# Attention output scaling moved from VectorE to ScalarE, with the residual add, store and load schedule and the expert low-weight preparation rearranged

A Trainium2 kernel in raw Bass, reviewed for correctness before it was run.

## The reference

~~~python
import numpy as np
import jax
import jax.numpy as jnp
def _softmax(x, axis=-1):
    return jax.nn.softmax(x, axis=axis)
def _gelu(x):
    return jax.nn.gelu(x, approximate=True)
def _silu(x):
    return jax.nn.silu(x)
def _sigmoid(x):
    return jax.nn.sigmoid(x)
def _layernorm(x, axis=-1, eps=1e-5):
    m = jnp.mean(x, axis=axis, keepdims=True)
    v = jnp.var(x, axis=axis, keepdims=True)
    return (x - m) / jnp.sqrt(v + eps)
def _scatter_add(tgt, idx, src, axis=0):
    return tgt.at[idx].add(src)
def _segment_sum(src, seg, n):
    return jax.ops.segment_sum(src, seg, n)
kernel_name = 'mk_metaformer_d1_conv_nchw512_0ce8b9'
def setup_inputs(seed: int = 0):
    np.random.seed(seed)
    _w = jnp.asarray
    def _rec_inputs():
        import jax
        import jax.numpy as jnp
        _gk = jax.random.key(seed)
        x = -0.0005207 + 1.001 * jax.random.normal(jax.random.fold_in(_gk, 1), (1, 512, 64, 64), jnp.float32)
        return x
    x = _rec_inputs()
    def _L0_conv_setup():
        import jax, jax.numpy as jnp
        import numpy as np
        B, C, H, W = (1, 512, 64, 64)
        HEADS, DH = (4, 128)
        SCALE = DH ** (-0.5)
        def rel_to_abs(x):
            b, h, l, _ = x.shape
            x = jnp.pad(x, ((0, 0), (0, 0), (0, 0), (0, 1)))
            flat = x.reshape(b, h, l * 2 * l)
            flat = jnp.pad(flat, ((0, 0), (0, 0), (0, l - 1)))
            return flat.reshape(b, h, l + 1, 2 * l - 1)[:, :, :l, l - 1:]
        def relative_logits_1d(q, rel_k):
            b, heads, hh, ww, d = q.shape
            logits = jnp.einsum('bhxyd,rd->bhxyr', q, rel_k)
            logits = logits.reshape(b, heads * hh, ww, 2 * ww - 1)
            logits = rel_to_abs(logits).reshape(b, heads, hh, ww, ww)
            return jnp.broadcast_to(logits[:, :, :, None], (b, heads, hh, hh, ww, ww))
        def rel_pos_bias(q, rel_height, rel_width):
            b = q.shape[0]
            q2 = q.reshape(b, HEADS, H, W, DH)
            lw = relative_logits_1d(q2, rel_width)
            lw = lw.transpose(0, 1, 2, 4, 3, 5).reshape(b, HEADS, H * W, H * W)
            qt = q2.transpose(0, 1, 3, 2, 4)
            lh = relative_logits_1d(qt, rel_height)
            lh = lh.transpose(0, 1, 4, 2, 5, 3).reshape(b, HEADS, H * W, H * W)
            return lw + lh
        key = jax.random.key(seed)
        k1, k2, k3, k4 = jax.random.split(key, 4)
        fmap = jax.random.normal(k1, (B, C, H, W), jnp.float32)
        w_qkv = jax.random.normal(k2, (3 * HEADS * DH, C), jnp.float32) * C ** (-0.5)
        rel_height = jax.random.normal(k3, (2 * H - 1, DH), jnp.float32) * SCALE
        rel_width = jax.random.normal(k4, (2 * W - 1, DH), jnp.float32) * SCALE
        return {'fmap': fmap, 'w_qkv': w_qkv, 'rel_height': rel_height, 'rel_width': rel_width}
    _L0_conv_all = _L0_conv_setup()
    _L0_conv_in = {k: v for k, v in _L0_conv_all.items() if k in ('w_qkv', 'rel_height', 'rel_width', )}
    del _L0_conv_all
    def _L0_ffn_setup():
        import jax, jax.numpy as jnp
        import numpy as np
        BINS = jnp.array([-1.5, -1.0, -0.5, 0.0, 0.5, 1.0, 1.5], dtype=jnp.float32)
        N_BINS = BINS.shape[0] + 1
        INDEX = 0
        key = jax.random.key(seed)
        k1, k2 = jax.random.split(key)
        x = jax.random.normal(k1, (8, 4096, 512), dtype=jnp.float32)
        W = jax.random.normal(k2, (N_BINS, 512, 512), dtype=jnp.float32) * 0.02
        return {'x': x, 'W': W}
    _L0_ffn_all = _L0_ffn_setup()
    _L0_ffn_in = {k: v for k, v in _L0_ffn_all.items() if k in ('W', )}
    del _L0_ffn_all
    return {
        "x": x,
        "L0_conv_w_qkv": _L0_conv_in["w_qkv"],
        "L0_conv_rel_height": _L0_conv_in["rel_height"],
        "L0_conv_rel_width": _L0_conv_in["rel_width"],
        "L0_ffn_W": _L0_ffn_in["W"],
    }
def reference(x, L0_conv_w_qkv, L0_conv_rel_height, L0_conv_rel_width, L0_ffn_W):
    import jax
    import jax.numpy as jnp
    def _L0_conv_ref(fmap, w_qkv, rel_height, rel_width):
        import jax, jax.numpy as jnp
        import numpy as np
        B, C, H, W = (1, 512, 64, 64)
        HEADS, DH = (4, 128)
        SCALE = DH ** (-0.5)
        def rel_to_abs(x):
            b, h, l, _ = x.shape
            x = jnp.pad(x, ((0, 0), (0, 0), (0, 0), (0, 1)))
            flat = x.reshape(b, h, l * 2 * l)
            flat = jnp.pad(flat, ((0, 0), (0, 0), (0, l - 1)))
            return flat.reshape(b, h, l + 1, 2 * l - 1)[:, :, :l, l - 1:]
        def relative_logits_1d(q, rel_k):
            b, heads, hh, ww, d = q.shape
            logits = jnp.einsum('bhxyd,rd->bhxyr', q, rel_k)
            logits = logits.reshape(b, heads * hh, ww, 2 * ww - 1)
            logits = rel_to_abs(logits).reshape(b, heads, hh, ww, ww)
            return jnp.broadcast_to(logits[:, :, :, None], (b, heads, hh, hh, ww, ww))
        def rel_pos_bias(q, rel_height, rel_width):
            b = q.shape[0]
            q2 = q.reshape(b, HEADS, H, W, DH)
            lw = relative_logits_1d(q2, rel_width)
            lw = lw.transpose(0, 1, 2, 4, 3, 5).reshape(b, HEADS, H * W, H * W)
            qt = q2.transpose(0, 1, 3, 2, 4)
            lh = relative_logits_1d(qt, rel_height)
            lh = lh.transpose(0, 1, 4, 2, 5, 3).reshape(b, HEADS, H * W, H * W)
            return lw + lh
        b = fmap.shape[0]
        qkv = jnp.einsum('oc,bchw->bohw', w_qkv, fmap)
        q, k, v = jnp.split(qkv, 3, axis=1)
        def to_heads(t):
            return t.reshape(b, HEADS, DH, H * W).transpose(0, 1, 3, 2)
        q, k, v = map(to_heads, (q, k, v))
        q = q * SCALE
        sim = jnp.einsum('bhid,bhjd->bhij', q, k)
        sim = sim + rel_pos_bias(q, rel_height, rel_width)
        attn = jax.nn.softmax(sim, axis=-1)
        out = jnp.einsum('bhij,bhjd->bhid', attn, v)
        return out.transpose(0, 1, 3, 2).reshape(b, HEADS * DH, H, W)
    def _L0_ffn_ref(x, W):
        import jax, jax.numpy as jnp
        import numpy as np
        BINS = jnp.array([-1.5, -1.0, -0.5, 0.0, 0.5, 1.0, 1.5], dtype=jnp.float32)
        N_BINS = BINS.shape[0] + 1
        INDEX = 0
        y = x[..., INDEX]
        mem = jnp.sum(y[..., None] > BINS, axis=-1)
        B, T, D = x.shape
        xf = x.reshape(B * T, D)
        memf = mem.reshape(B * T)
        out = jnp.zeros((B * T, W.shape[-1]), dtype=x.dtype)
        for k in range(N_BINS):
            sel = (memf == k)[:, None].astype(x.dtype)
            out = out + sel * (xf @ W[k])
        return out.reshape(B, T, W.shape[-1])
    def _gn(v, G=32, eps=1e-5):
        B_, C_, H_, W_ = v.shape
        g = v.reshape(B_, G, C_ // G, H_, W_)
        m = jnp.mean(g, axis=(2, 3, 4), keepdims=True)
        s = jnp.var(g, axis=(2, 3, 4), keepdims=True)
        return ((g - m) / jnp.sqrt(s + eps)).reshape(v.shape)
    def _ln_c(v, eps=1e-6):
        m = jnp.mean(v, axis=1, keepdims=True)
        s = jnp.var(v, axis=1, keepdims=True)
        return (v - m) / jnp.sqrt(s + eps)
    def _ln_t(v, eps=1e-5):
        m = jnp.mean(v, axis=-1, keepdims=True)
        s = jnp.var(v, axis=-1, keepdims=True)
        return (v - m) / jnp.sqrt(s + eps)
    def _to_tokens(v):
        B_, C_, H_, W_ = v.shape
        return v.reshape(B_, C_, H_ * W_).transpose(0, 2, 1)
    def _from_tokens(t, like):
        B_, C_, H_, W_ = like.shape
        return t.transpose(0, 2, 1).reshape(B_, C_, H_, W_)
    x = x + _L0_conv_ref(_ln_c(x), L0_conv_w_qkv, L0_conv_rel_height, L0_conv_rel_width)
    t = _to_tokens(x)
    t = t + _L0_ffn_ref(_ln_t(t), L0_ffn_W)
    x = _from_tokens(t, x)
    return x
_drawn_inputs = setup_inputs
def setup_inputs(seed=0):
    import zlib
    import numpy as np
    out = dict(_drawn_inputs(seed))
    spreads = {}
    factors = {}
    for name, (base, spread) in spreads.items():
        noise = np.random.default_rng([zlib.crc32(name.encode()), seed]).standard_normal(out[name].shape)
        drawn = base * np.exp(spread * noise) if base else spread * noise
        out[name] = jnp.asarray(drawn.astype(out[name].dtype))
    for name, factor in factors.items():
        out[name] = (out[name] * factor).astype(out[name].dtype)
    return out
~~~

## The kernel before

This version passed the check below.

Parts that the change does not touch are left out, as marked.

~~~python
from contextlib import ExitStack
import concourse.bass as bass
from concourse import mybir
from concourse.alu_op_type import AluOpType as ALU
P = 128
C = 512
CC = C // P
SIDE = 64
T = SIDE * SIDE
HEADS = 4
DH = C // HEADS
B = 512
NB = T // B
TPB = B // P
JT = T // P
BINS = 8
THRESHOLDS = [-1.5, -1.0, -0.5, 0.0, 0.5, 1.0, 1.5]
SCALE = DH ** -0.5
EPS_C = 1e-6
EPS_T = 1e-5
TILES = JT + BINS
LOG_P = P.bit_length() - 1
NORMED, PLACED, ROUTED = 6, 30, 34
REL = 2 * P
# ... lines 25 to 27 left out
ACT = mybir.ActivationFunctionType
AX = mybir.AxisListType
# ... lines 30 to 37 left out
def project(nc, sem, x_t, w_qkv_t, rel_t, ident_in, q_dram, k_dram, v_dram, rel_dram):
    OUTS = 3 * HEADS
    RING = 4
    PER = OUTS // RING
    NORM = 2 * TPB + 5 + TPB
    with ExitStack() as ctx:
        def sb(name, shape, dt=F32):
            return ctx.enter_context(nc.sbuf_tensor(name, shape, dt))
        def ps(name, cols=B):
            return ctx.enter_context(nc.psum_tensor(name, [P, cols], F32))
# ... lines 48 to 91 left out
        with nc.Block() as block:
# ... lines 93 to 201 left out
            def _(act):
# ... lines 203 to 244 left out
                act.wait_ge(small_loaded, 32)
                act.activation(rel_hi[:, :], rel_raw[:, :], ACT.Copy).then_inc(rel_hi_done, 1)
                for t in range(TPB):
                    norm_high(0, 0, t)
# ... lines 249 to 252 left out
            def _(dve):
# ... lines 254 to 262 left out
                def normalise(tb, p):
# ... lines 264 to 266 left out
                    dve.wait_ge(norm_step, n + 1)
                    dve.tensor_tensor(newton[:, :], rstd[:, :], rstd[:, :], ALU.mult).then_inc(norm_step, 1)
                    dve.wait_ge(norm_step, n + 2)
                    dve.scalar_tensor_tensor(out=newton[:, :], in0=mv[:, :, 1], scalar=EPS_C, in1=newton[:, :],
                                             op0=ALU.add, op1=ALU.mult).then_inc(norm_step, 1)
                    dve.wait_ge(norm_step, n + 3)
                    dve.tensor_scalar(newton[:, :], newton[:, :], -0.5, 1.5, ALU.mult, ALU.add).then_inc(norm_step, 1)
                    dve.wait_ge(norm_step, n + 4)
                    dve.tensor_tensor(rstd[:, :], rstd[:, :], newton[:, :], ALU.mult).then_inc(norm_step, 1)
                    dve.wait_ge(norm_step, n + 5)
                    for t in range(TPB):
                        dve.tensor_scalar(xn[:, t, :], x_in[p][:, t, :], mv[:, t, 0:1], rstd[:, t:t + 1],
                                          ALU.subtract, ALU.mult).then_inc(norm_step, 1)
                def norm_low(tb, p, t):
                    dve.wait_ge(x_hi_done, tb * TPB + t + 1)
# ... lines 282 to 290 left out
                def one(tb, p, more, more2):
                    for idx in range(OUTS):
# ... lines 293 to 297 left out
                        if more and idx >= OUTS - 1 - TPB and idx < OUTS - 1:
                            norm_low(tb + 1, 1 - p, idx - (OUTS - 1 - TPB))
                def low_w(i):
                    dve.wait_ge(w_hi_done, i + 1)
                    dve.tensor_tensor(w_lo[i][:, :, :], w_raw[i][:, :, :], f32(w_hi[i][:, :, :]), ALU.subtract) \
                       .then_inc(w_lo_done, 1)
                statistics(0, 0)
                normalise(0, 0)
# ... lines 306 to 313 left out
def attend(nc, sem, q_dram, k_dram, v_dram, rel_dram, x_t, h1_dram, stats, first, ident_in):
    NBLK = HEADS * NB
    CH = 1024
    CPT = T // CH
    STEPS = TPB * CPT
    JPC = CH // P
    POS = 4
    BANKS = 3
    AHEAD = BANKS - 1
    QUOTA = [0, 0, 0] + [4] * 7 + [2, 1, 1]
    FIRST = [sum(QUOTA[:s]) for s in range(len(QUOTA))]
    assert sum(QUOTA) == JT
    assert all(FIRST[2 * CPT + c] + AHEAD >= (c + 1) * JPC for c in range(CPT))
    START = 3
    OUT = len(QUOTA)
    with ExitStack() as ctx:
        def sb(name, shape, dt=F32):
            return ctx.enter_context(nc.sbuf_tensor(name, shape, dt))
# ... lines 332 to 350 left out
        score_ps = [ctx.enter_context(nc.psum_tensor(f"a_score{i}", [P, CH], F32)) for i in range(2)]
        pt_ps = [ctx.enter_context(nc.psum_tensor(f"a_pt{i}", [P, B], F32)) for i in range(BANKS)]
        o_ps = ctx.enter_context(nc.psum_tensor("a_o", [P, B], F32))
# ... lines 354 to 365 left out
        exp_done = sem("a_exp_done")
        turned = sem("a_turned")
        hi_done = sem("a_hi_done")
        lo_done = sem("a_lo_done")
        weighed = sem("a_weighed")
        o_copied = sem("a_o_copied")
        o_turned = sem("a_o_turned")
        total_done = sem("a_total_done")
        inv_done = sem("a_inv_done")
        o_done = sem("a_o_done")
        seen = sem("a_seen")
        stored = sem("a_stored")
        def rows(par, t):
            return rows01[par][t] if t < 2 else rows23[t - 2]
        def all_blocks(eng, one, tail):
            one(0, 0, 0)
            one(1, 1, 1)
            with eng.Fori(1, NBLK // 2) as m:
                one(m * 2, 0, 2)
                one(m * 2 + 1, 1, 2)
            tail(NBLK - 1, 1)
        with nc.Block() as block:
            @block.sync
            def _(sp):
                sp.sem_inc(biased, POS)
                sp.sem_inc(o_copied, 1)
                sp.sem_inc(o_turned, 1)
                sp.sem_inc(o_done, TPB)
                sp.sem_inc(stored, 16)
                def load_k(h, chunks, wait=True):
                    for c in chunks:
                        if wait:
                            sp.wait_ge(scored, h * NB * STEPS - CPT + c + 1)
                            own_wait(sp, passed)
                        sp.dma_start(f32(k_sb[:, :, c * CH:(c + 1) * CH]), k_dram[h, :, :, c * CH:(c + 1) * CH]) \
                          .then_inc(k_loaded[c], 16)
                def load_v(h, chunks, wait=True):
                    for c in chunks:
                        if wait:
                            sp.wait_ge(weighed, (h * NB - 1) * JT + (c + 1) * JPC)
                            own_wait(sp, passed)
                        sp.dma_start(f32(v_sb[:, :, c * CH:(c + 1) * CH]), v_dram[h, :, :, c * CH:(c + 1) * CH]) \
                          .then_inc(v_loaded[c], 16)
                def load_q(h, b, tiles, wait=True):
                    for t in tiles:
                        if wait:
                            sp.wait_ge(scored, (h * NB + b - 1) * STEPS + (t + 1) * CPT)
                            own_wait(sp, passed)
                        sp.dma_start(f32(q_sb[:, :, t * P:(t + 1) * P]), q_dram[h, :, :, bass.ds(b * B + t * P, P)]) \
                          .then_inc(q_loaded[t], 16)
                def load_bias(h, b, par, wait=True):
                    if wait:
                        sp.wait_ge(biased, (h * NB + b - 1) * STEPS + POS)
                        own_wait(sp, passed)
                    for xx in range(P // SIDE):
                        own = slice(xx * SIDE, (xx + 1) * SIDE)
                        src = rel_dram[h, bass.ds(b * B, B), :].rearrange("(k x y) r -> x y k r", x=P // SIDE, y=SIDE)[xx]
                        by_column = bass.AP(src.tensor, src.offset + (SIDE - 1),
                                            [[REL - 1, SIDE], [P * REL, TPB], [1, SIDE]])
                        sp.dma_start(lw[par][own, :, :], by_column).then_inc(bias_loaded[par], 16)
                        by_row = bass.AP(src.tensor, src.offset + (P + SIDE - 1 - xx) - b * (B // SIDE),
                                         [[REL, SIDE], [P * REL - P // SIDE, TPB], [1, SIDE]])
                        sp.dma_start(lh[par][own, :, :], by_row).then_inc(bias_loaded[par], 16)
                def place(dram, h, b):
                    return dram[bass.ds(b * B, B), bass.ds(h * DH, DH)].rearrange("(k p) d -> p k d", p=P)
                def store_out(h, b):
                    sp.wait_ge(o_done, (h * NB + b + 1) * TPB + TPB)
                    own_wait(sp, passed)
                    sp.dma_start(place(h1_dram, h, b), o_out[:, :, :]).then_inc(stored, 16)
                def load_x(h, b):
                    sp.dma_start(x_own[:, :, :], place(x_t, h, b)).then_inc(x_loaded, 16)
                load_q(0, 0, range(TPB), False)
                load_k(0, [0], False)
                load_bias(0, 0, 0, False)
                sp.dma_start(ident[:, :], ident_in).then_inc(const_loaded, 16)
                load_k(0, range(1, CPT), False)
                load_bias(0, 1, 1, False)
                load_v(0, range(CPT), False)
                load_x(0, 0)
                load_q(0, 1, range(TPB))
                def rest_of_head(h):
                    with sp.Fori(1, NB // 2) as i:
                        for u in range(2):
                            b = i * 2 + u
                            load_bias(h, b, u)
                            load_q(h, b, range(TPB - 1))
                            store_out(h, b - 2)
                            load_x(h, b - 1)
                            load_q(h, b, [TPB - 1])
                rest_of_head(0)
                with sp.Fori(1, HEADS) as h:
                    load_bias(h, 0, 0)
                    load_q(h, 0, range(TPB - 1))
                    load_k(h, range(2))
                    store_out(h - 1, NB - 2)
                    load_x(h - 1, NB - 1)
                    load_k(h, [2])
                    load_q(h, 0, [TPB - 1])
                    load_k(h, [3])
                    load_bias(h, 1, 1)
                    load_q(h, 1, [0])
                    load_v(h, [0])
                    load_q(h, 1, [1])
                    load_v(h, range(1, CPT))
                    load_q(h, 1, [2])
                    store_out(h - 1, NB - 1)
                    load_x(h, 0)
                    load_q(h, 1, [3])
                    rest_of_head(h)
                store_out(HEADS - 1, NB - 2)
                load_x(HEADS - 1, NB - 1)
                store_out(HEADS - 1, NB - 1)
                sp.wait_ge(stored, (NBLK + 1) * 16)
            @block.gpsimd
            def _(pool):
                def positions(n, par):
                    for s in range(STEPS):
                        t, c = divmod(s, CPT)
                        if s == 0:
                            pool.wait_ge(bias_loaded[par], 64 * (n // 2 + 1))
                        pool.wait_ge(biased, n * STEPS + s + 1)
                        own_wait(pool, passed)
                        rows_of = slice(c * (CH // SIDE), (c + 1) * (CH // SIDE))
                        pool.tensor_tensor(
                            pos[s % POS][:, :].rearrange("p (x y) -> p x y", y=SIDE),
                            lw[par][:, t, :].unsqueeze(1).to_broadcast([P, CH // SIDE, SIDE]),
                            lh[par][:, t, rows_of].unsqueeze(2).to_broadcast([P, CH // SIDE, SIDE]),
                            ALU.add).then_inc(pos_done, 1)
                with pool.Fori(0, NBLK // 2) as m:
                    for par in range(2):
                        positions(m * 2 + par, par)
            @block.tensor
            def _(pe):
                def score(n, par, s):
# ... lines 500 to 502 left out
                    if t == 0:
                        pe.wait_ge(k_loaded[c], 16 * (n // NB + 1))
                    pe.wait_ge(biased, n * STEPS + s - 1 + POS)
                    q = slice(t * P, (t + 1) * P)
                    for half in range(CH // B):
                        k = slice(c * CH + half * B, c * CH + (half + 1) * B)
                        out = score_ps[s % 2][:, half * B:(half + 1) * B]
                        mm = split_product(pe, out, q_sb[:, 0, q], q_sb[:, 1, q],
                                           k_sb[:, 0, k], k_sb[:, 1, k], True, True)
                    mm.then_inc(scored, 1)
                def turn(n, par, j):
                    g = n * JT + j
                    if j % JPC == 0:
                        pe.wait_ge(exp_done, n * STEPS + STEPS - CPT + j // JPC + 1)
                    if j == 0:
                        pe.wait_ge(o_done, (n + 1) * TPB)
                    if j >= BANKS:
                        pe.wait_ge(lo_done, g - BANKS + 1)
                    for t in range(TPB):
                        mm = pe.transpose(pt_ps[j % BANKS][:, t * P:(t + 1) * P], rows(par, t)[:, j * P:(j + 1) * P],
                                          ident[:, :])
                    mm.then_inc(turned, 1)
                def weigh(n, j):
                    g = n * JT + j
                    if j == 0:
                        pe.wait_ge(o_copied, n + 1)
                    if j % JPC == 0:
                        pe.wait_ge(v_loaded[j // JPC], 16 * (n // NB + 1))
                    pe.wait_ge(lo_done, g + 1)
                    split_product(pe, o_ps[:, :], v_sb[:, 0, j * P:(j + 1) * P], v_sb[:, 1, j * P:(j + 1) * P],
                                  p_hi[j % BANKS][:, :], p_lo[j % BANKS][:, :], j == 0, j == JT - 1).then_inc(weighed, 1)
                def turn_out(n):
                    pe.wait_ge(o_copied, n + 1 + 1)
                    for t in range(TPB):
                        mm = pe.transpose(turn_ps[:, t * P:(t + 1) * P], o_t[:, t * P:(t + 1) * P], ident[:, :])
                    mm.then_inc(o_turned, 1)
                def values(n, par, s):
                    if s == START - 1:
                        for j in range(AHEAD):
                            turn(n, par, j)
                    for j in range(FIRST[s], FIRST[s] + QUOTA[s]):
                        if j + AHEAD < JT:
                            turn(n, par, j + AHEAD)
                        weigh(n, j)
                def one(n, par, before):
                    for s in range(STEPS):
                        score(n, par, s)
# ... lines 550 to 560 left out
            def _(act):
# ... lines 562 to 566 left out
                                   accum_out=sums[par][:, t, c:c + 1]).then_inc(exp_done, 1)
                def high(n, j):
                    g = n * JT + j
                    act.wait_ge(turned, g + 1)
                    if j >= BANKS:
                        act.wait_ge(weighed, g - BANKS + 1)
                    act.activation(p_hi[j % BANKS][:, :], pt_ps[j % BANKS][:, :], ACT.Copy).then_inc(hi_done, 1)
                def copy_out(n):
                    act.wait_ge(weighed, (n + 1) * JT)
                    act.wait_ge(o_turned, n + 1)
                    act.activation(o_t[:, :], o_ps[:, :], ACT.Copy).then_inc(o_copied, 1)
                def highs(n, s):
                    if s == START - 1:
                        for j in range(AHEAD):
                            high(n, j)
                    for j in range(FIRST[s], FIRST[s] + QUOTA[s]):
                        if j + AHEAD < JT:
                            high(n, j + AHEAD)
                def last_tile(n, par, s):
                    chunks = {-1: [0, 1], START: [2], START + 1: [3]}.get(s, [])
                    for c in chunks:
                        exponent(n, par, TPB - 1, c)
                def one(n, par, before):
                    for s in range(-1, STEPS):
                        if before and s < OUT:
                            if s >= 0:
                                highs(n - 1, s)
                            last_tile(n - 1, 1 - par, s)
                        if before and s == OUT:
                            copy_out(n - 1)
                        if s >= CPT:
                            exponent(n, par, s // CPT - 1, s % CPT)
                def tail(n, par):
                    for s in range(-1, OUT):
                        if s >= 0:
                            highs(n, s)
                        last_tile(n, par, s)
                    copy_out(n)
                all_blocks(act, one, tail)
            @block.vector
            def _(dve):
                def bias(n, par, s):
                    t, c = divmod(s, CPT)
                    dve.wait_ge(pos_done, n * STEPS + s + 1)
                    dve.wait_ge(scored, n * STEPS + s + 1)
                    own_wait(dve, passed)
                    dve.tensor_tensor_reduce(
                        rows(par, t)[:, c * CH:(c + 1) * CH], score_ps[s % 2][:, :], pos[s % POS][:, :],
                        1.0, -3.0e38, ALU.add, ALU.max, tops[:, t, c:c + 1]).then_inc(biased, 1)
                def maximum(n, t):
                    dve.wait_ge(biased, n * STEPS + (t + 1) * CPT + POS)
                    dve.tensor_reduce(neg_top[:, t:t + 1], tops[:, t, :], AX.X, ALU.max, negate=True).then_inc(neg_done, 1)
                def low(n, j):
# ... lines 620 to 623 left out
                def lows(n, s):
                    if s == START - 1:
                        for j in range(AHEAD):
                            low(n, j)
                    for j in range(FIRST[s], FIRST[s] + QUOTA[s]):
                        if j + AHEAD < JT:
                            low(n, j + AHEAD)
                def denominators(n, par):
                    dve.wait_ge(exp_done, (n + 1) * STEPS)
                    dve.tensor_reduce(total[:, :], sums[par][:, :, :], AX.X, ALU.add).then_inc(total_done, 1)
                    dve.wait_ge(total_done, n + 1)
                    dve.reciprocal(inv[:, :], total[:, :]).then_inc(inv_done, 1)
                def scale_out(n):
                    dve.wait_ge(inv_done, n + 1)
                    dve.wait_ge(o_turned, n + 1 + 1)
                    dve.wait_ge(x_loaded, 16 * (n + 1))
                    dve.wait_ge(stored, 16 * (n + 1))
                    for t in range(TPB):
                        dve.scalar_tensor_tensor(out=o_out[:, t, :], in0=turn_ps[:, t * P:(t + 1) * P],
                                                 scalar=inv[:, t:t + 1], in1=x_own[:, t, :], op0=ALU.mult,
                                                 op1=ALU.add).then_inc(o_done, 1)
                def statistics(n):
                    dve.wait_ge(o_done, (n + 2) * TPB)
                    own_wait(dve, passed)
                    for t in range(TPB):
                        dve.bn_stats(stats[:, bass.ds(n * TPB + t, 1), :].rearrange("p t s -> p (t s)"),
                                     o_out[:, t, :]).then_inc(seen, 1)
                    dve.tensor_copy(first[:, bass.ds(n * TPB, TPB)], o_out[:, :, 0]).then_inc(seen, 1)
                def one(n, par, before):
                    for s in range(STEPS):
                        t, c = divmod(s, CPT)
                        bias(n, par, s)
                        if before and s < OUT:
                            lows(n - 1, s)
                        if c == CPT - 1:
                            maximum(n, t)
                        if before == 2 and s == START + 1:
                            statistics(n - 2)
                        if before and s == START + 2:
                            denominators(n - 1, 1 - par)
                        if before and s == OUT + 1:
                            scale_out(n - 1)
                def tail(n, par):
                    statistics(n - 1)
                    for s in range(OUT):
                        lows(n, s)
                    denominators(n, par)
                    scale_out(n)
                    statistics(n)
                all_blocks(dve, one, tail)
def bin_experts(nc, sem, h1_dram, stats, first, w_bins, steps_in, tri_in, ident_in, out):
    RING = 4
    assert TILES % RING == 0
    EARLY = 2
    with ExitStack() as ctx:
        def sb(name, shape, dt=F32):
            return ctx.enter_context(nc.sbuf_tensor(name, shape, dt))
# ... lines 681 to 724 left out
        count_ps = ctx.enter_context(nc.psum_tensor("f_count", [P, 2, BINS * JT], F32))
        slot_ps = ctx.enter_context(nc.psum_tensor("f_slot_ps", [P, TILES], F32))
        bank = [ctx.enter_context(nc.psum_tensor(f"f_bank{i}", [P, C], F32)) for i in range(2)]
        turn_ps = [ctx.enter_context(nc.psum_tensor(f"f_turn{i}", [P, C], F32)) for i in range(2)]
        passed = sem("f_passed")
        const_loaded = sem("f_const_loaded")
        set_done = sem("f_set_done")
        tri_done = sem("f_tri_done")
        w_loaded = [sem(f"f_w_loaded{k}") for k in range(BINS)]
        w_hi_done = sem("f_w_hi_done")
        w_lo_done = sem("f_w_lo_done")
        norm_stored = sem("f_norm_stored")
        stats_done = sem("f_stats_done")
        dev_done = sem("f_dev_done")
        route_step = sem("f_route_step")
        counted = sem("f_counted")
        bins_done = sem("f_bins_done")
        lanes_done = sem("f_lanes_done")
        numbered = sem("f_numbered")
        slots_filled = sem("f_slots_filled")
        slots_done = sem("f_slots_done")
        from_done = sem("f_from_done")
        gathered = [sem(f"f_gathered{i}") for i in range(RING)]
        xf_done = sem("f_xf_done")
        turned = sem("f_turned")
        hi_done = sem("f_hi_done")
        lo_done = sem("f_lo_done")
        product_done = sem("f_product_done")
        res_done = sem("f_res_done")
        scattered = [sem(f"f_scattered{i}") for i in range(RING)]
        def low_w(eng, k):
            eng.wait_ge(w_hi_done, k + 1)
            eng.tensor_tensor(w_rest[:, k, :, :].bitcast(F32R), w_rest[:, k, :, :], f32(w_hi[:, k, :, :]), ALU.subtract) \
               .then_inc(w_lo_done, 1)
        def all_tiles(eng, one):
            for j in range(2 * RING):
                one(j, j % RING)
            with eng.Fori(2, TILES // RING - 1) as m:
                for i in range(RING):
                    one(m * RING + i, i, True, True)
            for i in range(RING):
                one(TILES - RING + i, i)
        with nc.Block() as block:
# ... lines 768 to 779 left out
            @block.gpsimd
            def _(pool):
                for i in range(2):
                    pool.memset(upto[i][:, :, 0:JT], 0.0).then_inc(set_done, 1)
                    pool.memset(ends[i][:, 0:BINS], 0.0).then_inc(set_done, 1)
                pool.memset(eps[:, :], EPS_T).then_inc(set_done, 1)
                pool.memset(above[:, 0, :], 1.0).then_inc(set_done, 1)
                pool.memset(above[:, BINS, :], 0.0).then_inc(set_done, 1)
                for k in range(EARLY):
                    low_w(pool, k)
                pool.wait_ge(route_step, PLACED + 1)
                pool.tensor_tensor(number_in_tile[:, :, :], in_tile[:, :, :],
                                   numbers.unsqueeze(2).to_broadcast([P, JT, TILES]), ALU.mult).then_inc(numbered, 1)
                pool.wait_ge(norm_stored, 16)
                def gather(j, i):
                    pool.wait_ge(from_done, j + 1)
                    own_wait(pool, passed)
                    pool.indirect_dma_start(h1[i][:, :], None, h1_dram, bass.IndirectOffsetOnAxis(from_row[i][:, :], 0)) \
                        .then_inc(gathered[i], 16)
                def scatter(j, i):
                    pool.indirect_dma_start(out, bass.IndirectOffsetOnAxis(to_row[i][:, :], 0), res[i][:, :], None,
                                            bounds_check=T - 1, oob_is_err=False).then_inc(scattered[i], 16)
                def one(j, i, before=False, after=False):
                    if before or j >= 1:
                        pool.wait_ge(res_done, j)
                        own_wait(pool, passed)
                        scatter(j - 1, (i - 1) % RING)
                    if after or j + RING - 1 < TILES:
# ... lines 808 to 810 left out
                all_tiles(pool, one)
                pool.wait_ge(res_done, TILES)
                scatter(TILES - 1, RING - 1)
                for i in range(RING):
                    pool.wait_ge(scattered[i], 16 * (TILES // RING))
            @block.tensor
            def _(pe):
                def turn(j, i):
# ... lines 819 to 822 left out
                    mm.then_inc(turned, 1)
                def one(j, i, before=False, after=False):
                    if after or j + 1 < TILES:
                        turn(j + 1, i + 1)
                    bin_no = pe.value_load(tile_bin[0:1, bass.ds(j, 1)], min_val=0, max_val=BINS - 1)
                    pe.wait_ge(w_lo_done, bin_no + 1)
                    pe.wait_ge(lo_done, j + 1)
                    if before or j >= 2:
# ... lines 831 to 852 left out
            def _(act):
                def high(j, i, before=False, after=False):
                    act.wait_ge(turned, j + 1)
                    if before or j >= 2:
                        act.wait_ge(product_done, j - 1)
                    act.activation(xf_hi[i % 2][:, :, :], turn_ps[i % 2][:, :].rearrange("p (c t) -> p c t", c=CC),
                                   ACT.Copy).then_inc(hi_done, 1)
                act.wait_ge(set_done, 7)
                act.wait_ge(stats_done, JT)
                act.activation(dev[:, :], mv[:, :, 1], ACT.Sqrt, bias=eps[:, 0:1]).then_inc(dev_done, 1)
                act.wait_ge(const_loaded, 48)
                act.activation(tri[:, :], tri_raw[:, :], ACT.Copy).then_inc(tri_done, 1)
                for k in range(BINS):
                    act.wait_ge(w_loaded[k], 16)
                    act.activation(w_hi[:, k, :, :], w_rest[:, k, :, :], ACT.Copy).then_inc(w_hi_done, 1)
                all_tiles(act, high)
            @block.vector
            def _(dve):
# ... lines 871 to 875 left out
                dve.wait_ge(route_step, 1)
                dve.tensor_tensor(newton[:, :], root[:, :], root[:, :], ALU.mult).then_inc(route_step, 1)
                dve.wait_ge(route_step, 2)
                dve.scalar_tensor_tensor(out=newton[:, :], in0=mv[:, :, 1], scalar=EPS_T, in1=newton[:, :],
                                         op0=ALU.add, op1=ALU.mult).then_inc(route_step, 1)
                dve.wait_ge(route_step, 3)
                dve.tensor_scalar(newton[:, :], newton[:, :], -0.5, 1.5, ALU.mult, ALU.add).then_inc(route_step, 1)
                dve.wait_ge(route_step, 4)
                dve.tensor_tensor(norm[:, :, 1], root[:, :], newton[:, :], ALU.mult).then_inc(route_step, 1)
                dve.tensor_copy(norm[:, :, 0], mv[:, :, 0]).then_inc(route_step, 1)
                dve.tensor_tensor(y[:, :], first[:, 0:JT], mv[:, :, 0], ALU.subtract).then_inc(route_step, 1)
                dve.wait_ge(route_step, 7)
                dve.tensor_tensor(y[:, :], y[:, :], norm[:, :, 1], ALU.mult).then_inc(route_step, 1)
                dve.wait_ge(route_step, 8)
                dve.wait_ge(set_done, 7)
# ... lines 891 to 910 left out
                dve.wait_ge(route_step, 16)
                dve.tensor_reduce(ends[0][:, BINS:], filled[:, :, :], AX.X, ALU.add).then_inc(route_step, 1)
                for i in range(3):
                    dve.wait_ge(route_step, 17 + i)
# ... lines 915 to 920 left out
                dve.tensor_tensor(place[:, :, :], count_ps[:, 0, :].rearrange("p (k t) -> p k t", k=BINS),
                                  sums[:, :, JT - 1:2 * JT - 1], ALU.add).then_inc(route_step, 1)
                dve.wait_ge(route_step, 22)
                dve.tensor_tensor(place[:, :, :], place[:, :, :], starts[:, :].unsqueeze(2).to_broadcast([P, BINS, JT]),
                                  ALU.add).then_inc(route_step, 1)
                dve.wait_ge(route_step, 23)
                dve.tensor_tensor(place[:, :, :], place[:, :, :], f32(in_bin[:, :, :]), ALU.mult).then_inc(route_step, 1)
                dve.wait_ge(route_step, 24)
                dve.tensor_reduce(slot_f[:, :], place[:, :, :].rearrange("p k t -> p t k"), AX.X, ALU.add) \
# ... lines 930 to 944 left out
                   .then_inc(lanes_done, 1)
                dve.tensor_tensor(passed_ends[:, :, :],
                                  tile_numbers.unsqueeze(2).to_broadcast([P, TILES, BINS - 1]),
                                  ends[1][:, BINS:2 * BINS - 1].unsqueeze(1).to_broadcast([P, TILES, BINS - 1]),
                                  ALU.is_ge).then_inc(route_step, 1)
                dve.wait_ge(route_step, 32)
                dve.tensor_reduce(tile_bin_f[:, :], passed_ends[:, :, :], AX.X, ALU.add).then_inc(route_step, 1)
                dve.wait_ge(route_step, 33)
                dve.tensor_copy(tile_bin[:, :], tile_bin_f[:, :]).then_inc(route_step, 1)
                dve.wait_ge(slots_filled, 1)
                dve.tensor_scalar(to_all[:, :], slot_ps[:, :], float(T), None, ALU.add).then_inc(slots_done, 1)
                dve.tensor_scalar(from_all[:, :], slot_ps[:, :], float(T), T - 1.0, ALU.add, ALU.min).then_inc(slots_done, 1)
                def gather_rows(j, i):
                    dve.tensor_copy(from_row[i][:, :], from_all[:, bass.ds(j, 1)]) \
                       .then_inc(from_done, 1)
                def normalise(j, i):
                    dve.wait_ge(gathered[i], 16 * (j // RING + 1))
                    own_wait(dve, passed)
                    dve.tensor_scalar(xf[i % 2][:, :], h1[i][:, 0:C], h1[i][:, C:C + 1], h1[i][:, C + 1:C + 2],
                                      ALU.subtract, ALU.mult).then_inc(xf_done, 1)
                def low(j, i):
                    dve.wait_ge(hi_done, j + 1)
                    dve.tensor_tensor(xf_lo[i % 2][:, :, :], turn_ps[i % 2][:, :].rearrange("p (c t) -> p c t", c=CC),
                                      f32(xf_hi[i % 2][:, :, :]), ALU.subtract).then_inc(lo_done, 1)
                def result(j, i, before):
                    if before or j >= RING:
                        dve.wait_ge(scattered[i], 16 * (j // RING))
# ... lines 972 to 974 left out
                    own_wait(dve, passed)
                    dve.tensor_tensor(res[i][:, :], bank[i % 2][:, :], h1[i][:, 0:C], ALU.add).then_inc(res_done, 1)
                def one(j, i, before=False, after=False):
                    if after or j + RING - 1 < TILES:
                        gather_rows(j + RING - 1, (i - 1) % RING)
                    if before or j >= 1:
                        result(j - 1, (i - 1) % RING, before)
                    if after or j + 1 < TILES:
                        low(j + 1, (i + 1) % RING)
                    if after or j + 2 < TILES:
                        normalise(j + 2, (i + 2) % RING)
                    if not before and j == 0:
                        for k in range(EARLY + 1, BINS):
                            low_w(dve, k)
                dve.wait_ge(slots_done, 2)
                for j in range(RING - 1):
                    gather_rows(j, j)
                dve.wait_ge(w_lo_done, EARLY)
                low_w(dve, EARLY)
                normalise(0, 0)
                normalise(1, 1)
                low(0, 0)
                all_tiles(dve, one)
                result(TILES - 1, RING - 1, True)
def metaformer_block(nc, x_t, w_qkv_t, rel_t, w_bins, ident, steps, tri, out):
    def dram(name, shape):
        return nc.dram_tensor(name, shape, F32, kind="Internal").ap()
    q_dram = dram("q_halves", [HEADS, P, 2, T])
# ... lines 1003 to 1006 left out
    with ExitStack() as ctx:
        def sem(name):
            return ctx.enter_context(nc.semaphore(name))
        project(nc, sem, x_t, w_qkv_t, rel_t, ident, q_dram, k_dram, v_dram, rel_dram)
        stats = ctx.enter_context(nc.sbuf_tensor("h1_stats", [P, HEADS * JT, 6], F32))
        first = ctx.enter_context(nc.sbuf_tensor("h1_first", [P, HEADS * JT], F32))
        attend(nc, sem, q_dram, k_dram, v_dram, rel_dram, x_t, h1_dram, stats, first, ident)
        bin_experts(nc, sem, h1_dram, stats, first, w_bins, steps, tri, ident, out)
def kernel(x, L0_conv_w_qkv, L0_conv_rel_height, L0_conv_rel_width, L0_ffn_W):
# ... lines 1016 to 1022 left out
    steps = np.tile(np.concatenate([THRESHOLDS, np.arange(JT) * P, np.arange(TILES), np.arange(P)]), (P, 1))
# ... lines 1024 to 1034 left out
    ins = [nc.dram_tensor(name, a.shape, F32, kind="ExternalInput").ap() for name, a in arrays.items()]
    out = nc.dram_tensor("out", (T, C), F32, kind="ExternalOutput").ap()
# ... lines 1037 to 1040 left out
~~~

## The change

The change takes work off VectorE in the attention phase. ScalarE now scales the transposed output by the reciprocal denominators, writing it back into `o_t`, and VectorE adds the input for the whole block in one `tensor_tensor`, one block later than before. The SyncE order of bias, query, store and input loads is rebuilt around that later add, and the last block computes its denominators earlier so that ScalarE can scale promptly. In the expert phase the low weight parts are shared out differently, with GpSimd taking the last bin.

~~~diff
--- before.py
+++ after.py
@@ -371,8 +371,9 @@
         o_copied = sem("a_o_copied")
         o_turned = sem("a_o_turned")
         total_done = sem("a_total_done")
         inv_done = sem("a_inv_done")
+        scaled = sem("a_scaled")
         o_done = sem("a_o_done")
         seen = sem("a_seen")
         stored = sem("a_stored")
         def rows(par, t):
@@ -389,9 +390,10 @@
             def _(sp):
                 sp.sem_inc(biased, POS)
                 sp.sem_inc(o_copied, 1)
                 sp.sem_inc(o_turned, 1)
-                sp.sem_inc(o_done, TPB)
+                sp.sem_inc(scaled, 1)
+                sp.sem_inc(o_done, 1)
                 sp.sem_inc(stored, 16)
                 def load_k(h, chunks, wait=True):
                     for c in chunks:
                         if wait:
@@ -428,9 +430,9 @@
                         sp.dma_start(lh[par][own, :, :], by_row).then_inc(bias_loaded[par], 16)
                 def place(dram, h, b):
                     return dram[bass.ds(b * B, B), bass.ds(h * DH, DH)].rearrange("(k p) d -> p k d", p=P)
                 def store_out(h, b):
-                    sp.wait_ge(o_done, (h * NB + b + 1) * TPB + TPB)
+                    sp.wait_ge(o_done, h * NB + b + 1 + 1)
                     own_wait(sp, passed)
                     sp.dma_start(place(h1_dram, h, b), o_out[:, :, :]).then_inc(stored, 16)
                 def load_x(h, b):
                     sp.dma_start(x_own[:, :, :], place(x_t, h, b)).then_inc(x_loaded, 16)
@@ -442,40 +444,40 @@
                 load_bias(0, 1, 1, False)
                 load_v(0, range(CPT), False)
                 load_x(0, 0)
                 load_q(0, 1, range(TPB))
+                def around(h, b, par, out, x):
+                    load_bias(h, b, par)
+                    load_q(h, b, [0])
+                    store_out(*out)
+                    load_x(*x)
+                    load_q(h, b, range(1, TPB))
                 def rest_of_head(h):
-                    with sp.Fori(1, NB // 2) as i:
+                    around(h, 3, 1, (h, 0), (h, 1))
+                    with sp.Fori(2, NB // 2) as i:
                         for u in range(2):
                             b = i * 2 + u
-                            load_bias(h, b, u)
-                            load_q(h, b, range(TPB - 1))
-                            store_out(h, b - 2)
-                            load_x(h, b - 1)
-                            load_q(h, b, [TPB - 1])
+                            around(h, b, u, (h, b - 3), (h, b - 2))
+                load_bias(0, 2, 0)
+                load_q(0, 2, range(TPB))
                 rest_of_head(0)
                 with sp.Fori(1, HEADS) as h:
-                    load_bias(h, 0, 0)
-                    load_q(h, 0, range(TPB - 1))
-                    load_k(h, range(2))
+                    around(h, 0, 0, (h - 1, NB - 3), (h - 1, NB - 2))
+                    load_k(h, range(CPT))
+                    load_bias(h, 1, 1)
+                    load_q(h, 1, [0])
                     store_out(h - 1, NB - 2)
                     load_x(h - 1, NB - 1)
-                    load_k(h, [2])
-                    load_q(h, 0, [TPB - 1])
-                    load_k(h, [3])
-                    load_bias(h, 1, 1)
-                    load_q(h, 1, [0])
                     load_v(h, [0])
                     load_q(h, 1, [1])
                     load_v(h, range(1, CPT))
-                    load_q(h, 1, [2])
-                    store_out(h - 1, NB - 1)
-                    load_x(h, 0)
-                    load_q(h, 1, [3])
+                    load_q(h, 1, [2, 3])
+                    around(h, 2, 0, (h - 1, NB - 1), (h, 0))
                     rest_of_head(h)
-                store_out(HEADS - 1, NB - 2)
-                load_x(HEADS - 1, NB - 1)
-                store_out(HEADS - 1, NB - 1)
+                for b in range(NB - 3, NB):
+                    store_out(HEADS - 1, b)
+                    if b + 1 < NB:
+                        load_x(HEADS - 1, b + 1)
                 sp.wait_ge(stored, (NBLK + 1) * 16)
             @block.gpsimd
             def _(pool):
                 def positions(n, par):
@@ -514,9 +516,9 @@
                     g = n * JT + j
                     if j % JPC == 0:
                         pe.wait_ge(exp_done, n * STEPS + STEPS - CPT + j // JPC + 1)
                     if j == 0:
-                        pe.wait_ge(o_done, (n + 1) * TPB)
+                        pe.wait_ge(scaled, n + 1)
                     if j >= BANKS:
                         pe.wait_ge(lo_done, g - BANKS + 1)
                     for t in range(TPB):
                         mm = pe.transpose(pt_ps[j % BANKS][:, t * P:(t + 1) * P], rows(par, t)[:, j * P:(j + 1) * P],
@@ -572,10 +574,17 @@
                         act.wait_ge(weighed, g - BANKS + 1)
                     act.activation(p_hi[j % BANKS][:, :], pt_ps[j % BANKS][:, :], ACT.Copy).then_inc(hi_done, 1)
                 def copy_out(n):
                     act.wait_ge(weighed, (n + 1) * JT)
-                    act.wait_ge(o_turned, n + 1)
+                    act.wait_ge(o_done, n + 1)
                     act.activation(o_t[:, :], o_ps[:, :], ACT.Copy).then_inc(o_copied, 1)
+                def scale_out(n):
+                    act.wait_ge(inv_done, n + 1)
+                    act.wait_ge(o_turned, n + 1 + 1)
+                    for t in range(TPB):
+                        own = slice(t * P, (t + 1) * P)
+                        ins = act.activation(o_t[:, own], turn_ps[:, own], ACT.Copy, scale=inv[:, t:t + 1])
+                    ins.then_inc(scaled, 1)
                 def highs(n, s):
                     if s == START - 1:
                         for j in range(AHEAD):
                             high(n, j)
@@ -595,14 +604,17 @@
                         if before and s == OUT:
                             copy_out(n - 1)
                         if s >= CPT:
                             exponent(n, par, s // CPT - 1, s % CPT)
+                        if before and s == STEPS - 1:
+                            scale_out(n - 1)
                 def tail(n, par):
                     for s in range(-1, OUT):
                         if s >= 0:
                             highs(n, s)
                         last_tile(n, par, s)
                     copy_out(n)
+                    scale_out(n)
                 all_blocks(act, one, tail)
             @block.vector
             def _(dve):
                 def bias(n, par, s):
@@ -632,19 +644,16 @@
                     dve.wait_ge(exp_done, (n + 1) * STEPS)
                     dve.tensor_reduce(total[:, :], sums[par][:, :, :], AX.X, ALU.add).then_inc(total_done, 1)
                     dve.wait_ge(total_done, n + 1)
                     dve.reciprocal(inv[:, :], total[:, :]).then_inc(inv_done, 1)
-                def scale_out(n):
-                    dve.wait_ge(inv_done, n + 1)
-                    dve.wait_ge(o_turned, n + 1 + 1)
+                def add_input(n):
+                    dve.wait_ge(scaled, n + 1 + 1)
                     dve.wait_ge(x_loaded, 16 * (n + 1))
                     dve.wait_ge(stored, 16 * (n + 1))
-                    for t in range(TPB):
-                        dve.scalar_tensor_tensor(out=o_out[:, t, :], in0=turn_ps[:, t * P:(t + 1) * P],
-                                                 scalar=inv[:, t:t + 1], in1=x_own[:, t, :], op0=ALU.mult,
-                                                 op1=ALU.add).then_inc(o_done, 1)
+                    dve.tensor_tensor(o_out[:, :, :], o_t[:, :].rearrange("p (t d) -> p t d", t=TPB), x_own[:, :, :],
+                                      ALU.add).then_inc(o_done, 1)
                 def statistics(n):
-                    dve.wait_ge(o_done, (n + 2) * TPB)
+                    dve.wait_ge(o_done, n + 1 + 1)
                     own_wait(dve, passed)
                     for t in range(TPB):
                         dve.bn_stats(stats[:, bass.ds(n * TPB + t, 1), :].rearrange("p t s -> p (t s)"),
                                      o_out[:, t, :]).then_inc(seen, 1)
@@ -657,19 +666,20 @@
                             lows(n - 1, s)
                         if c == CPT - 1:
                             maximum(n, t)
                         if before == 2 and s == START + 1:
+                            add_input(n - 2)
                             statistics(n - 2)
                         if before and s == START + 2:
                             denominators(n - 1, 1 - par)
-                        if before and s == OUT + 1:
-                            scale_out(n - 1)
                 def tail(n, par):
+                    add_input(n - 1)
                     statistics(n - 1)
                     for s in range(OUT):
                         lows(n, s)
-                    denominators(n, par)
-                    scale_out(n)
+                        if s == START:
+                            denominators(n, par)
+                    add_input(n)
                     statistics(n)
                 all_blocks(dve, one, tail)
 def bin_experts(nc, sem, h1_dram, stats, first, w_bins, steps_in, tri_in, ident_in, out):
     RING = 4
@@ -732,8 +742,9 @@
         tri_done = sem("f_tri_done")
         w_loaded = [sem(f"f_w_loaded{k}") for k in range(BINS)]
         w_hi_done = sem("f_w_hi_done")
         w_lo_done = sem("f_w_lo_done")
+        last_w_done = sem("f_last_w_done")
         norm_stored = sem("f_norm_stored")
         stats_done = sem("f_stats_done")
         dev_done = sem("f_dev_done")
         route_step = sem("f_route_step")
@@ -751,12 +762,12 @@
         lo_done = sem("f_lo_done")
         product_done = sem("f_product_done")
         res_done = sem("f_res_done")
         scattered = [sem(f"f_scattered{i}") for i in range(RING)]
-        def low_w(eng, k):
+        def low_w(eng, k, done):
             eng.wait_ge(w_hi_done, k + 1)
             eng.tensor_tensor(w_rest[:, k, :, :].bitcast(F32R), w_rest[:, k, :, :], f32(w_hi[:, k, :, :]), ALU.subtract) \
-               .then_inc(w_lo_done, 1)
+               .then_inc(done, 1)
         def all_tiles(eng, one):
             for j in range(2 * RING):
                 one(j, j % RING)
             with eng.Fori(2, TILES // RING - 1) as m:
@@ -785,12 +796,13 @@
                 pool.memset(eps[:, :], EPS_T).then_inc(set_done, 1)
                 pool.memset(above[:, 0, :], 1.0).then_inc(set_done, 1)
                 pool.memset(above[:, BINS, :], 0.0).then_inc(set_done, 1)
                 for k in range(EARLY):
-                    low_w(pool, k)
+                    low_w(pool, k, w_lo_done)
                 pool.wait_ge(route_step, PLACED + 1)
                 pool.tensor_tensor(number_in_tile[:, :, :], in_tile[:, :, :],
                                    numbers.unsqueeze(2).to_broadcast([P, JT, TILES]), ALU.mult).then_inc(numbered, 1)
+                low_w(pool, BINS - 1, last_w_done)
                 pool.wait_ge(norm_stored, 16)
                 def gather(j, i):
                     pool.wait_ge(from_done, j + 1)
                     own_wait(pool, passed)
@@ -950,8 +962,11 @@
                 dve.wait_ge(route_step, 32)
                 dve.tensor_reduce(tile_bin_f[:, :], passed_ends[:, :, :], AX.X, ALU.add).then_inc(route_step, 1)
                 dve.wait_ge(route_step, 33)
                 dve.tensor_copy(tile_bin[:, :], tile_bin_f[:, :]).then_inc(route_step, 1)
+                dve.wait_ge(w_lo_done, EARLY)
+                low_w(dve, EARLY, w_lo_done)
+                low_w(dve, EARLY + 1, w_lo_done)
                 dve.wait_ge(slots_filled, 1)
                 dve.tensor_scalar(to_all[:, :], slot_ps[:, :], float(T), None, ALU.add).then_inc(slots_done, 1)
                 dve.tensor_scalar(from_all[:, :], slot_ps[:, :], float(T), T - 1.0, ALU.add, ALU.min).then_inc(slots_done, 1)
                 def gather_rows(j, i):
@@ -983,15 +998,15 @@
                         low(j + 1, (i + 1) % RING)
                     if after or j + 2 < TILES:
                         normalise(j + 2, (i + 2) % RING)
                     if not before and j == 0:
-                        for k in range(EARLY + 1, BINS):
-                            low_w(dve, k)
+                        for k in range(EARLY + 2, BINS - 1):
+                            low_w(dve, k, w_lo_done)
+                        dve.wait_ge(last_w_done, 1)
+                        dve.sem_inc(w_lo_done, 1)
                 dve.wait_ge(slots_done, 2)
                 for j in range(RING - 1):
                     gather_rows(j, j)
-                dve.wait_ge(w_lo_done, EARLY)
-                low_w(dve, EARLY)
                 normalise(0, 0)
                 normalise(1, 1)
                 low(0, 0)
                 all_tiles(dve, one)
~~~

## The check

The check is the build for the chip, then a run in the instruction-level simulator with its race detector on. The run must end, and the outputs must be finite and agree with the reference within bounds. The ways it can end:

A. it passes
B. a data race: two accesses to the same memory (SBUF, PSUM or DRAM) that nothing orders, a PSUM bank conflict among them
C. a semaphore race: a wait that different increments can meet, or an increment or clear that is not ordered with a wait and can change what the wait sees
D. deadlock or hang: instructions wait on each other for ever, whether the build finds the cycle, the simulator stops, or the run times out
E. NaN or inf turns up in an output or on the way
F. wrong values: finite, but they differ from the reference by more than the check allows
G. a read of memory that was never written or still holds another tile's data, or an access out of bounds
H. the build refuses the kernel: no space, an operand or instruction that the hardware rules do not allow, or a check of the builder such as low-precision accumulation
I. the chip stops the program with an error

## The review, before the run

**`o_t`.** The chain is `copy_out(n)` write, `turn_out(n)` read, `scale_out(n)` overwrite, `add_input(n)` read.
- The overwrite waits `o_turned, n + 1 + 1`, which is the initial one plus turns 0..n.
- The add waits `scaled, n + 1 + 1`.
- The next `copy_out` waits `o_done, n + 1`, so `add_input(n-1)` has finished. Safe.

**`turn_ps`.** Its declaration is not shown. The sizes shown already fill all eight PSUM banks, so it must share one. `turn(n, 0)` waits `scaled, n + 1`, so `scale_out(n-1)` has read it. PE program order then gates every later write. Safe.

**`inv`.** `denominators(n)` waits for the last exponent of block n. On ScalarE that comes after `scale_out(n-1)`. Safe.

**`o_out`, `x_own`.** `add_input(n)` waits `x_loaded` and `stored` at 16(n+1). `store_out` waits for n+2 on `o_done`, and `load_x` follows it in SyncE order. Statistics of the previous block come before that block's successor's `denominators`, and the `inv_done` and `scaled` chain orders them before the next write. Safe.

**SyncE order.** `around(h, b, …)` stores block b-3 after `scored` shows four steps of block b-1. `add_input(b-3)` sits at step 4 of that same block, and the remaining query tiles are for block b. The head change and the final three stores each load x exactly once per block. No cycle here.

**Main loop on VectorE.** `denominators(n-1)` stays at step `START + 2` = 5, after `lows(n-1, 5)`. ScalarE issues the last exponent chunk at step 4. This is sound.

**Tail on VectorE.** This place deserves the least trust. The new code runs `if s == START: denominators(n, par)` inside the loop over `lows`.
- `FIRST[3]` = 0, `FIRST[4]` = 4 and `AHEAD` = 2. After `lows(31, 3)` VectorE has issued low 0..5 only.
- `denominators` then blocks on `dve.wait_ge(exp_done, (n + 1) * STEPS)` = 512, which needs all four chunks of the last tile.
- ScalarE's `tail` runs `highs(n, s)` before `last_tile(n, par, s)`, and chunk 3 belongs to `START + 1` = 4. So high 6..9 must finish before the 512th exponent.
- With base = 31·32, `high(9)` waits `weighed` ≥ base + 7, which is weigh 0..6. It also needs turn 9.
- `weigh(6)` waits `lo_done` ≥ base + 7, which is low 6. `turn(9)` waits for the same count.
- Low 6 belongs to `lows(31, 4)`, behind the blocked `denominators`.

The cycle is: VectorE waits for exponent chunk 3, ScalarE waits in `high(9)`, PE waits in `weigh(6)`, and PE's wait needs VectorE. `high(8)` passes because it needs only weigh 0..5, so the chain stops exactly one low short. `exp_done` gets no initial increment: SyncE seeds only `biased`, `o_copied`, `o_turned`, `scaled`, `o_done` and `stored`. The wait in `turn`, `n * STEPS + STEPS - CPT + j // JPC + 1`, confirms that count. The old tail ran every low first. One step later (`START + 1`) would have been enough.

**Expert phase.** `dve.sem_inc(w_lo_done, 1)` follows `low_w(6)` with no wait on its completion. The Trainium skill's PSUM page says a sequencer-only increment can fire before earlier engine work completes. `w_lo_done` could then read 7 while bin 6 is unfinished. This is a second concern, but it comes after the attention phase.

**Operands and numerics.** `ACT.Copy` with a per-partition `scale` is a supported form, all operands are 4-byte, and the rearranged `o_t` view matches `o_out`. Scaling then adding in fp32 gives the same arithmetic apart from rounding.

Chances: A 3%, B 2%, C 2%, D 89%, E 0.5%, F 1%, G 0.5%, H 1.5%, I 0.5%.

Forecast: D

## The result

The version deadlocked.

~~~text
DeadlockException: Deadlock detected!
simulate(): machine quiescent with 45 timeline(s) still parked — deadlock:
  core 0 I-3388: parked on SemWait { wait: SyncWait { sync_type: semaphore, id: 159, ant_name: Some("a_o_done"), wait_mode: sem_ge_imm, wait_value: Some(33), wait_reg: None }, receive_overhead_ns: 0 }
  core 0 I-5282: parked on DeviceAcquire { device: Engine { engine: PE, component: WAIT_STAGE }, role: OTHER, parts: DeviceParts { mask: 65535, mode: 0 } }
  core 0 I-5282: parked on SemWait { wait: SyncWait { sync_type: semaphore, id: 152, ant_name: Some("a_lo_done"), wait_mode: sem_ge_imm, wait_value: Some(999), wait_reg: None }, receive_overhead_ns: 29 }
  core 0 I-5283: parked on DeviceAcquire { device: Engine { engine: PE, component: WAIT_STAGE }, role: OTHER, parts: DeviceParts { mask: 65535, mode: 0 } }
  core 0 I-5284: parked on DeviceAcquire { device: Engine { engine: PE, component: WAIT_STAGE }, role: OTHER, parts: DeviceParts { mask: 65535, mode: 0 } }
  core 0 I-5286: parked on DeviceAcquire { device: Engine { engine: PE, component: WAIT_STAGE }, role: OTHER, parts: DeviceParts { mask: 65535, mode: 0 } }
  core 0 I-5287: parked on DeviceAcquire { device: Engine { engine: PE, component: WAIT_STAGE }, role: OTHER, parts: DeviceParts { mask: 65535, mode: 0 } }
  core 0 I-5288: parked on DeviceAcquire { device: Engine { engine: PE, component: WAIT_STAGE }, role: OTHER, parts: DeviceParts { mask: 65535, mode: 0 } }
  core 0 I-5289: parked on DeviceAcquire { device: Engine { engine: PE, component: WAIT_STAGE }, role: OTHER, parts: DeviceParts { mask: 65535, mode: 0 } }
  core 0 I-5291: parked on DeviceAcquire { device: Engine { engine: PE, component: WAIT_STAGE }, role: OTHER, parts: DeviceParts { mask: 65535, mode: 0 } }
  core 0 I-6093: parked on SemWait { wait: SyncWait { sync_type: semaphore, id: 150, ant_name: Some("a_turned"), wait_mode: sem_ge_imm, wait_v
~~~

## The repair

A later version passed the same check. Against the failing version:

~~~diff
--- before.py
+++ after.py
@@ -670,19 +670,19 @@
                             add_input(n - 2)
                             statistics(n - 2)
                         if before and s == START + 2:
                             denominators(n - 1, 1 - par)
                 def tail(n, par):
                     add_input(n - 1)
                     statistics(n - 1)
                     for s in range(OUT):
                         lows(n, s)
-                        if s == START:
+                        if s == START + 2:
                             denominators(n, par)
                     add_input(n)
                     statistics(n)
                 all_blocks(dve, one, tail)
 def bin_experts(nc, sem, h1_dram, stats, first, w_bins, steps_in, tri_in, ident_in, out):
     RING = 4
     assert TILES % RING == 0
     EARLY = 2
     with ExitStack() as ctx:
~~~

## Why

**The fault.** In the VectorE `tail` the change puts `denominators(n, par)` inside the loop over `lows`, under `if s == START:`. `START` is 3. The last block is n = 31, because `NBLK` is 4 · 8 = 32. Its tile base is 31 · 32 = 992, and its wait in `denominators` is `exp_done, (n + 1) * STEPS` = 32 · 16 = 512.

**What each engine does in the tail, in code order**

- **VectorE.** Step 2 issues low 0 and 1. Step 3 has `FIRST[3]` = 0 and a quota of 4, so with `AHEAD` = 2 it issues low 2 to 5. `lo_done` reaches 992 + 6 = 998. VectorE then enters `denominators` and waits for 512. Low 6 is the first call of `lows(31, 4)`, behind that wait.
- **ScalarE.** Chunks 0 and 1 of the last tile run at step -1, and chunk 2 at step `START`. Chunk 3 belongs to `START + 1` = 4. There `highs(n, s)` is called before `last_tile(n, par, s)`, so high 6 to 9 come first. Until chunk 3 runs, `exp_done` stands at 511.
- **PE.** At step 4, `values` runs turn 6, weigh 4, turn 7, weigh 5, turn 8, weigh 6, turn 9. Turn 8 needs 992 + 8 - 3 + 1 = 998 and passes. Weigh 6 needs `lo_done` ≥ 992 + 6 + 1 = 999 and stops. Turn 9 stands behind it and would need 999 too.

ScalarE passes high 8 and reaches `high(9)`. The first wait there is `turned, g + 1` = 1002, and only 1001 turns have been done.

So VectorE waits for ScalarE's chunk 3, ScalarE waits for PE's turn 9, PE waits in weigh 6 for VectorE's low 6, and low 6 is behind VectorE's own wait.

**The tool's message.** The wait on `a_lo_done` for 999 is weigh 6, and the PE entries with later ids are queued behind it. The `a_turned` entry fits `high(9)`, but its value is cut off. The wait on `a_o_done` for 33 is `store_out(HEADS - 1, NB - 1)`: 24 + 7 + 1 + 1 = 33. It is a victim, since `add_input(31)` stands behind the stuck VectorE. `o_done` stands at 32, the seed plus `add_input` 0 to 30. The rearranged main schedule had therefore run as far as the tail.

**The repair.** Its only changed line is `if s == START + 2:`. VectorE now issues low 6 to 9 at step 4 and low 10 to 13 at step 5 before it waits. Low 6 frees weigh 6, then turn 9, then high 9. ScalarE then reaches chunk 3, `exp_done` comes to 512, and `denominators` goes on. This removes the cycle, not just the report. It is also the position that `one` already uses, `before and s == START + 2`. Placing the call at `START + 1`, or after the loop as before the change, should also break the cycle (not run).

Everything else in the change stands as it was in the version that passed: `scale_out` on ScalarE, `add_input`, `around` on SyncE and the low-weight sharing. None of it caused the deadlock.

**Not settled.** The printed message breaks off before any VectorE entry, so the wait for 512 is derived, not seen. The bodies of `low`, of `exponent` and of PE's tail are partly or wholly left out. The counts assume one increment of `lo_done` per low.

## On a chip

A chip would hang as well: the waits form a cycle through VectorE, ScalarE and PE, and nothing outside it increments `exp_done`, `turned` or `lo_done`. This rests on the code and on the Trainium skill's page on debugging hangs, which lists an unsatisfiable set of semaphore waits as a cause of a kernel hang; no chip run is shown.

## The review in hindsight

The review was right, and for the right reason. The deciding step was to count the tail's `lows` up to the new wait ("VectorE has issued low 0..5 only") and to set that against ScalarE's order, in which `highs(n, s)` precedes `last_tile(n, par, s)`. That gave 998 against 999, the number the simulator printed. It also found the main loop's position at `START + 2` sound, and that is the one the repair adopts.

One detail is out of order. The review names `high(9)`'s wait on `weighed` first and adds "It also needs turn 9." In the code `act.wait_ge(turned, g + 1)` comes first, so ScalarE parks on `turned`, which the cut-off `a_turned` entry fits. The cycle is the same either way.

The second concern, `dve.sem_inc(w_lo_done, 1)` after `low_w` of bin 6, is left unchanged by the repair, and the later version passed. The check therefore does not object to it, but that does not clear it for a chip: by the page the review names, the increment can fire before `low_w` of bin 6 completes. No chip run is shown.

## What to carry to other kernels

When a wait is moved earlier in one engine's stream, list what that engine has issued before it. Then follow the awaited increment back through the other engines' program order, and see whether it needs something the moved wait now holds back. In a software pipeline count this to the exact tile: here one missing low, 998 against 999, closed the cycle. Check prologue and tail separately from the loop body, since here the loop body ran through and only the tail hung.
